# A change to a kernel

A Trainium2 kernel in Tile for eight cores. Each change is traced through the code before it is run; then its result is given, and at the end why.

## The inputs

From the reference program:

~~~python
kernel_name = 'mk_adj_resnorm_d1_adj_r2_8c29f2'
_drawn_inputs = setup_float32
def setup_float32(seed: int=0):
    np.random.seed(seed)
    _w = jnp.asarray
    def _rec_inputs():
        import jax
        import jax.numpy as jnp
        _gk = jax.random.key(0)
        x = -0.000929 + 1 * jax.random.normal(jax.random.fold_in(_gk, 1), (1354, 128), jnp.float32)
        _a = jax.random.bernoulli(jax.random.fold_in(_gk, 2), 0.00295421, (1354, 1354))
        _af = _a.astype(jnp.float32)
        adj = _af
        return (x, adj)
    x, adj = _rec_inputs()
    def _L0_gnn_setup():
        import jax, jax.numpy as jnp
        import numpy as np
        N = 4096
        F_IN = 128
        FILTERS = 128
        EDGE_PROB = 0.004
        key = jax.random.key(0)
        k_x, k_a, k_w1, k_w2, k_w3 = jax.random.split(key, 5)
        x = jax.random.normal(k_x, (N, F_IN), dtype=jnp.float32)
        A = (jax.random.uniform(k_a, (N, N)) < EDGE_PROB).astype(jnp.float32)
        scale = 1.0 / np.sqrt(F_IN)
        W1 = jax.random.normal(k_w1, (F_IN, FILTERS), dtype=jnp.float32) * scale
        W2 = jax.random.normal(k_w2, (F_IN, FILTERS), dtype=jnp.float32) * scale
        W3 = jax.random.normal(k_w3, (F_IN, FILTERS), dtype=jnp.float32) * scale
        return {'x': x, 'A': A, 'W1': W1, 'W2': W2, 'W3': W3}
    _L0_gnn_all = _L0_gnn_setup()
    _L0_gnn_in = {k: v for k, v in _L0_gnn_all.items() if k in ('W1', 'W2', 'W3')}
    del _L0_gnn_all
    return {'x': x, 'adj': adj, 'L0_gnn_W1': _L0_gnn_in['W1'], 'L0_gnn_W2': _L0_gnn_in['W2'], 'L0_gnn_W3': _L0_gnn_in['W3']}
def setup_float32(seed=0):
    import zlib
    import numpy as np
    out = dict(_drawn_inputs(seed))
    spreads = {}
    factors = {}
    for name, (base, spread) in spreads.items():
        noise = np.random.default_rng([zlib.crc32(name.encode()), seed]).standard_normal(out[name].shape)
        drawn = base * np.exp(spread * noise) if base else spread * noise
        out[name] = jnp.asarray(drawn.astype(out[name].dtype))
    for name, factor in factors.items():
        out[name] = (out[name] * factor).astype(out[name].dtype)
    return out
def setup_inputs():
    return {k: jnp.asarray(v).astype(jnp.bfloat16) for k, v in setup_float32(0).items()}
~~~

## The kernel

This version passes the check below.

~~~python
import concourse.bass as bass
from concourse import mybir
from concourse.masks import make_identity
N, F, C = 1354, 128, 8
J, Q = 11, 15
OWN = J * Q
MAIN = C * OWN
L = N - MAIN
M = MAIN // J
JS = ((0, 6), (6, 5))
KT = J + 1
SUB = (Q * 6, Q * 5)
NT = (SUB[0], L + SUB[1])
NO = (0, NT[0])
NN = sum(NT)
BASE = (0, L)
BF = mybir.dt.bfloat16
FP = mybir.dt.float32
PSUM = bass.MemoryType.PSUM
GROUPS = [list(range(C))]
def input_shard_spec():
    return {}
def kernel(tc, ins, outs):
    nc = tc.nc
    x, adj = ins["x"], ins["adj"]
    w = [ins["L0_gnn_W%d" % i] for i in (1, 2, 3)]
    out = outs[0]
    ACT = mybir.ActivationFunctionType
    ALU = mybir.AluOpType
    EN = mybir.EngineType
    with (
        tc.sbuf_pool(name="sb", bufs=1) as sb,
        tc.tile_pool(name="ptr", bufs=2, space=PSUM) as ptr,
        tc.tile_pool(name="pa", bufs=1, space=PSUM) as pa,
    ):
        wz = sb.tile([128, 512], BF, name="wz")
        nc.vector.memset(wz[:], 0.0)
        eps = sb.tile([128, 1], FP, name="eps")
        nc.vector.memset(eps[:], 9e-5)
        junk = sb.tile([128, 1], FP, name="junk")
        nc.scalar.activation(junk[:], eps[:], ACT.Sqrt)
        ident = sb.tile([128, 128], BF, name="ident")
        make_identity(nc, ident[:])
        ident3 = sb.tile([128, 128], BF, name="ident3")
        nc.vector.tensor_scalar_mul(ident3[:], ident[:], 3.0)
        ar = [sb.tile([NT[t], N], BF, name="ar%d" % t) for t in range(2)]
        xr = [sb.tile([NT[t], F], BF, name="xr%d" % t) for t in range(2)]
        xg = sb.tile([M, J, F], BF, name="xg")
        xl = sb.tile([L, F], BF, name="xl")
        wt = [sb.tile([F, F], BF, name="w%d" % i) for i in range(3)]
        def own(eng, src):
            off = nc.s_assert_within(eng.partition_id() * OWN, 0, MAIN - OWN)
            return src[bass.ds(off, OWN), :].rearrange("(q j) k -> q j k", j=J)
        def jrange(rows, t):
            j0, nj = JS[t]
            return rows[:, j0:j0 + nj, :]
        nc.sync.dma_start(out=ar[0][:], in_=jrange(own(nc.sync, adj), 0))
        nc.scalar.dma_start(out=xg[:], in_=x[0:MAIN, :].rearrange("(p j) f -> p j f", j=J))
        nc.scalar.dma_start(out=ar[1][L:NT[1], :], in_=jrange(own(nc.scalar, adj), 1))
        nc.gpsimd.dma_start(out=ar[1][0:L, :], in_=adj[MAIN:N, :])
        nc.gpsimd.dma_start(out=xl[:], in_=x[MAIN:N, :])
        nc.sync.dma_start(out=xr[0][:], in_=jrange(own(nc.sync, x), 0))
        nc.sync.dma_start(out=xr[1][L:NT[1], :], in_=jrange(own(nc.sync, x), 1))
        nc.sync.dma_start(out=xr[1][0:L, :], in_=x[MAIN:N, :])
        for i in range(3):
            nc.scalar.dma_start(out=wt[i][:], in_=w[i][:, :])
        gat = [[sb.tile([M, JS[t][1], F], BF, name="g%d_%d" % (s, t)) for t in range(2)] for s in range(3)]
        at = sb.tile([M, KT, NN], BF, name="at")
        y = [[sb.tile([NT[t], F], BF, name="y%d_%d" % (s, t)) for t in range(2)] for s in range(3)]
        yt = [sb.tile([F, NN], BF, name="yt%d" % s) for s in range(3)]
        def cols(t):
            return slice(NO[t], NO[t] + NT[t])
        pwarm = pa.tile([128, 512], FP, name="pwarm")
        def warm(n):
            for _ in range(n):
                nc.tensor.matmul(pwarm[:], wz[:, 0:128], wz[:], start=True, stop=True)
        with (
            tc.manual_schedule(engines={EN.PE}),
            tc.collective(
                replica_groups=GROUPS, sems=6,
                shared_outs=[gat[s][t][:] for s in range(3) for t in range(2)],
            ) as cc,
        ):
            def send(s, t):
                inc = cc.remote_dma_broadcast_einops(
                    gat[s][t][:], y[s][t][BASE[t]:NT[t], :], remote_sem=cc.sems[2 * s + t],
                    repeat="R (q j) f -> S (R q) j f", sizes={"j": JS[t][1]})
                cc.wait_inc(cc.sems[2 * s + t], inc, acquire=[gat[s][t][:]])
            warm(10)
            pl = pa.tile([L, NN], BF, name="misc")
            for t in range(2):
                for c, (j0, nj) in enumerate(JS):
                    p = ptr.tile([M, 6, 128], BF, name="ptr")
                    for j in range(j0, j0 + nj):
                        nc.tensor.transpose(p[:, j - j0, 0:NT[t]], ar[t][:, j:MAIN:J], ident[:NT[t], :NT[t]])
                    copy = nc.vector.tensor_copy if c == 0 else nc.scalar.copy
                    copy(at[:, j0:j0 + nj, cols(t)], p[:, 0:nj, 0:NT[t]])
                nc.tensor.transpose(pl[:, cols(t)], ar[t][:, MAIN:N], ident[:NT[t], :NT[t]])
            nc.vector.tensor_copy(at[0:L, J, :], pl[:])
            def ktiles(s):
                if s == 0:
                    tiles = [(slice(0, M), j, xg[:, j, :]) for j in range(J)]
                    return tiles + [(slice(0, L), J, xl[:])]
                tiles = [(slice(0, M), j, gat[s - 1][0][:, j, :]) for j in range(6)]
                tiles += [(slice(0, L), J, y[s - 1][1][0:L, :])]
                tiles += [(slice(0, M), 6 + j, gat[s - 1][1][:, j, :]) for j in range(5)]
                return tiles
            pf = [pa.tile([NT[t], F], FP, name="pf%d" % t) for t in range(2)]
            def own_part(s):
                p = pa.tile([F, NN], BF, name="misc")
                for t in range(2):
                    nc.tensor.transpose(p[:, cols(t)], y[s][t][:], ident[:NT[t], :NT[t]])
                nc.scalar.copy(yt[s][:], p[:])
                for t in range(2):
                    nc.tensor.matmul(pf[t][:], yt[s][:, cols(t)], wt[s][:], start=False, stop=False)
            for s in range(2):
                kt = ktiles(s)
                p = [pa.tile([NT[t], F], FP, name="acc%d" % t) for t in range(2)]
                if s == 0:
                    order = [(t, i) for t in range(2) for i in range(KT)]
                else:
                    order = [(t, i) for c in (range(0, 7), range(7, KT)) for t in range(2) for i in c]
                for t, i in order:
                    ks, j, rhs = kt[i]
                    nc.tensor.matmul(p[t][:], at[ks, j, cols(t)], rhs, start=(i == 0), stop=(i == KT - 1))
                    if i == KT - 1:
                        nc.vector.tensor_copy(y[s][t][:], p[t][:])
                        send(s, t)
                if s == 0:
                    for t in range(2):
                        nc.tensor.matmul(pf[t][:], ident3[:NT[t], :NT[t]], xr[t][:], start=True, stop=False)
                own_part(s)
            kt = ktiles(2)
            p3 = pa.tile([F, NN], FP, name="misc")
            for i, (ks, j, lhs) in enumerate(kt):
                nc.tensor.matmul(p3[:], lhs, at[ks, j, :], start=(i == 0), stop=(i == KT - 1))
            nc.vector.tensor_copy(yt[2][:, cols(0)], p3[:, cols(0)])
            nc.scalar.copy(yt[2][:, cols(1)], p3[:, cols(1)])
            for t in range(2):
                nc.tensor.matmul(pf[t][:], yt[2][:, cols(t)], wt[2][:], start=False, stop=True)
            for t in range(2):
                st = sb.tile([NT[t], 6], FP, name="st%d" % t)
                mv = sb.tile([NT[t], 2], FP, name="mv%d" % t)
                rs = sb.tile([NT[t], 1], FP, name="rs%d" % t)
                nc.vector.bn_stats(st[:], pf[t][:])
                nc.vector.bn_aggr(mv[:], st[:])
                nc.scalar.activation(rs[:], mv[:, 1:2], ACT.Sqrt, bias=eps[:NT[t], :])
                nc.vector.reciprocal(rs[:], rs[:])
                nc.vector.tensor_scalar(y[2][t][:], pf[t][:], mv[:, 0:1], rs[:], op0=ALU.subtract, op1=ALU.mult)
                send(2, t)
        om = out[0:MAIN, :].rearrange("(p j) f -> p j f", j=J)
        nc.scalar.dma_start(out=out[MAIN:N, :], in_=y[2][1][0:L, :])
        nc.sync.dma_start(out=om[:, 0:6, :], in_=gat[2][0][:])
        nc.scalar.dma_start(out=om[:, 6:11, :], in_=gat[2][1][:])
~~~

## The check

Each version is built for the chip and then run in the instruction-level simulator with its race detector on. The run must end, and the outputs must be finite and agree with the reference within bounds. A version can fail by a data race, a semaphore race, a deadlock, NaN or inf, wrong values, a read of memory that it has not written, or a refusal by the build. The simulator fills memory that was never written with NaN and refuses most reads of bytes that still belong to an earlier tile. Tile gives a tile its slot at its first write; tiles of one tag take their slots in the order in which the code first writes them, while other ready work may be reordered; a deadlock over slots is found when the kernel is built. The race detector takes semaphore waits and drains, with what follows from them, as order. Queue order serves between TensorE's matmuls and transposes, except in the row-tile case below; on another engine it does not order a compute instruction's write after an earlier compute instruction's read, whatever the distance. It also counts as data races, when nothing orders them, two engines on one PSUM bank and 32-partition quadrant, reads included; two matmuls from different row tiles of one tiling mode into one bank and quadrant; and two Pool instructions in which different Q7 cores both read or both write the same 16 partitions, the cores being counted from each operand's start partition. A wait on an engine's compute instruction covers its earlier compute instructions. Most reads of SBUF or PSUM bytes last written under another tensor's name are refused, padding included.

## Change 1, to the kernel above

~~~diff
--- before.py
+++ after.py
@@ -2,18 +2,19 @@
 from concourse import mybir
 from concourse.masks import make_identity
 N, F, C = 1354, 128, 8
-J, Q = 11, 15
-OWN = J * Q
-MAIN = C * OWN
+Q = 15
+M = C * Q
+J = (6, 5)
+MAIN = M * sum(J)
 L = N - MAIN
-M = MAIN // J
-JS = ((0, 6), (6, 5))
-KT = J + 1
-SUB = (Q * 6, Q * 5)
-NT = (SUB[0], L + SUB[1])
-NO = (0, NT[0])
-NN = sum(NT)
+R = (Q * J[0], Q * J[1])
 BASE = (0, L)
+AN = (R[0], L + R[1])
+OFF = (0, AN[0])
+W = OFF[1] + 128
+H = F // 2
+ARW = MAIN + 128
+FA = (1, 1)
 BF = mybir.dt.bfloat16
 FP = mybir.dt.float32
 PSUM = bass.MemoryType.PSUM
@@ -28,127 +29,162 @@
     ACT = mybir.ActivationFunctionType
     ALU = mybir.AluOpType
     EN = mybir.EngineType
+    AX = mybir.AxisListType
+    def jm(t):
+        return t[0:MAIN, :].rearrange("(j m) f -> m j f", m=M)
+    def span(c):
+        return slice(c * J[0], c * J[0] + J[c])
     with (
         tc.sbuf_pool(name="sb", bufs=1) as sb,
-        tc.tile_pool(name="ptr", bufs=2, space=PSUM) as ptr,
+        tc.tile_pool(name="ptr", bufs=3, space=PSUM) as ptr,
         tc.tile_pool(name="pa", bufs=1, space=PSUM) as pa,
     ):
         wz = sb.tile([128, 512], BF, name="wz")
         nc.vector.memset(wz[:], 0.0)
-        eps = sb.tile([128, 1], FP, name="eps")
-        nc.vector.memset(eps[:], 9e-5)
-        junk = sb.tile([128, 1], FP, name="junk")
-        nc.scalar.activation(junk[:], eps[:], ACT.Sqrt)
+        ar = [sb.tile([AN[t], ARW], BF, name="ar%d" % t) for t in range(2)]
+        xr = [sb.tile([AN[t], F], BF, name="xr%d" % t) for t in range(2)]
+        xg = [sb.tile([M, J[c], F], BF, name="xg%d" % c) for c in range(2)]
+        xl = sb.tile([128, F], BF, name="xl")
+        wt = [sb.tile([F, F], BF, name="w%d" % i) for i in range(3)]
+        wc = [sb.tile([F, F], BF, name="wc%d" % i) for i in range(3)]
+        at = [sb.tile([128, 6, W], BF, name="at%d" % c) for c in range(2)]
+        xt = sb.tile([F, W], BF, name="xt")
+        vt = [sb.tile([F, 128], BF, name="vt%d" % t) for t in range(2)]
+        gat = [[[sb.tile([M, J[t], H], BF, name="g%d_%d_%d" % (s, t, h)) for h in range(2)]
+                for t in range(2)] for s in range(2)]
+        y = [[[sb.tile([AN[t], H], BF, name="y%d_%d_%d" % (s, t, h)) for h in range(2)]
+              for t in range(2)] for s in range(2)]
+        yo = [sb.tile([AN[t], F], BF, name="yo%d" % t) for t in range(2)]
+        go = [sb.tile([C * J[t] * FA[t], Q // FA[t], F], BF, name="go%d" % t) for t in range(2)]
+        nc.vector.memset(xl[:], 0.0)
+        nc.scalar.dma_start(out=xg[0][:], in_=jm(x)[:, span(0), :])
+        nc.scalar.dma_start(out=ar[1][0:L, 0:N], in_=adj[MAIN:N, :])
+        base = nc.s_assert_within(nc.sync.partition_id() * Q, 0, M - Q)
+        def own(src, t):
+            return src[0:MAIN, :].rearrange("(j m) k -> j m k", m=M)[span(t), bass.ds(base, Q), :]
+        for t in range(2):
+            nc.sync.dma_start(out=ar[t][BASE[t]:AN[t], 0:N], in_=own(adj, t))
+        nc.sync.dma_start(out=xg[1][:], in_=jm(x)[:, span(1), :])
+        for t in range(2):
+            nc.sync.dma_start(out=xr[t][BASE[t]:AN[t], :], in_=own(x, t))
         ident = sb.tile([128, 128], BF, name="ident")
         make_identity(nc, ident[:])
+        nc.gpsimd.dma_start(out=xl[0:L, :], in_=x[MAIN:N, :])
+        nc.gpsimd.dma_start(out=xr[1][0:L, :], in_=x[MAIN:N, :])
+        for i in (2, 1, 0):
+            nc.gpsimd.dma_start(out=wt[i][:], in_=w[i][:, :])
+        junk = sb.tile([128, 1], FP, name="junk")
+        nc.vector.memset(junk[:], 1.0)
+        nc.scalar.activation(junk[:], junk[:], ACT.Square)
+        for t in range(2):
+            nc.vector.memset(ar[t][:, N:ARW], 0.0)
+            nc.vector.memset(at[t][:, :, OFF[1] + AN[1] - 1:W], 0.0)
+            nc.vector.memset(vt[t][:, AN[t] - AN[t] % 2:128], 0.0)
+        nc.vector.memset(xt[:, OFF[1] + AN[1] - 1:W], 0.0)
+        mones = sb.tile([128, 128], BF, name="mones")
+        nc.vector.memset(mones[:], -3.0 / F)
         ident3 = sb.tile([128, 128], BF, name="ident3")
         nc.vector.tensor_scalar_mul(ident3[:], ident[:], 3.0)
-        ar = [sb.tile([NT[t], N], BF, name="ar%d" % t) for t in range(2)]
-        xr = [sb.tile([NT[t], F], BF, name="xr%d" % t) for t in range(2)]
-        xg = sb.tile([M, J, F], BF, name="xg")
-        xl = sb.tile([L, F], BF, name="xl")
-        wt = [sb.tile([F, F], BF, name="w%d" % i) for i in range(3)]
-        def own(eng, src):
-            off = nc.s_assert_within(eng.partition_id() * OWN, 0, MAIN - OWN)
-            return src[bass.ds(off, OWN), :].rearrange("(q j) k -> q j k", j=J)
-        def jrange(rows, t):
-            j0, nj = JS[t]
-            return rows[:, j0:j0 + nj, :]
-        nc.sync.dma_start(out=ar[0][:], in_=jrange(own(nc.sync, adj), 0))
-        nc.scalar.dma_start(out=xg[:], in_=x[0:MAIN, :].rearrange("(p j) f -> p j f", j=J))
-        nc.scalar.dma_start(out=ar[1][L:NT[1], :], in_=jrange(own(nc.scalar, adj), 1))
-        nc.gpsimd.dma_start(out=ar[1][0:L, :], in_=adj[MAIN:N, :])
-        nc.gpsimd.dma_start(out=xl[:], in_=x[MAIN:N, :])
-        nc.sync.dma_start(out=xr[0][:], in_=jrange(own(nc.sync, x), 0))
-        nc.sync.dma_start(out=xr[1][L:NT[1], :], in_=jrange(own(nc.sync, x), 1))
-        nc.sync.dma_start(out=xr[1][0:L, :], in_=x[MAIN:N, :])
-        for i in range(3):
-            nc.scalar.dma_start(out=wt[i][:], in_=w[i][:, :])
-        gat = [[sb.tile([M, JS[t][1], F], BF, name="g%d_%d" % (s, t)) for t in range(2)] for s in range(3)]
-        at = sb.tile([M, KT, NN], BF, name="at")
-        y = [[sb.tile([NT[t], F], BF, name="y%d_%d" % (s, t)) for t in range(2)] for s in range(3)]
-        yt = [sb.tile([F, NN], BF, name="yt%d" % s) for s in range(3)]
-        def cols(t):
-            return slice(NO[t], NO[t] + NT[t])
+        for i in (2, 1, 0):
+            ws = sb.tile([F, 1], FP, name="ws%d" % i)
+            nc.vector.tensor_reduce(ws[:], wt[i][:], axis=AX.X, op=ALU.add)
+            nc.vector.tensor_scalar_mul(ws[:], ws[:], -1.0 / F)
+            nc.vector.tensor_scalar(wc[i][:], wt[i][:], ws[:], None, op0=ALU.add)
         pwarm = pa.tile([128, 512], FP, name="pwarm")
-        def warm(n):
+        def warm(n, width=128):
             for _ in range(n):
-                nc.tensor.matmul(pwarm[:], wz[:, 0:128], wz[:], start=True, stop=True)
+                nc.tensor.matmul(pwarm[:, 0:width], wz[:, 0:128], wz[:, 0:width], start=True, stop=True)
+        shared = [gat[s][t][h][:] for s in range(2) for t in range(2) for h in range(2)] + [go[t][:] for t in range(2)]
         with (
             tc.manual_schedule(engines={EN.PE}),
-            tc.collective(
-                replica_groups=GROUPS, sems=6,
-                shared_outs=[gat[s][t][:] for s in range(3) for t in range(2)],
-            ) as cc,
+            tc.collective(replica_groups=GROUPS, sems=len(shared), shared_outs=shared) as cc,
         ):
-            def send(s, t):
+            def bcast(sem, dst, src, pattern, **sizes):
                 inc = cc.remote_dma_broadcast_einops(
-                    gat[s][t][:], y[s][t][BASE[t]:NT[t], :], remote_sem=cc.sems[2 * s + t],
-                    repeat="R (q j) f -> S (R q) j f", sizes={"j": JS[t][1]})
-                cc.wait_inc(cc.sems[2 * s + t], inc, acquire=[gat[s][t][:]])
-            warm(10)
-            pl = pa.tile([L, NN], BF, name="misc")
+                    dst, src, remote_sem=cc.sems[sem], repeat=pattern, sizes=sizes)
+                cc.wait_inc(cc.sems[sem], inc, acquire=[dst])
+            def send(s, t, h):
+                bcast(4 * s + 2 * t + h, gat[s][t][h][:], y[s][t][h][BASE[t]:AN[t], :],
+                      "R (j q) f -> S (R q) j f", j=J[t])
+            warm(7, 512)
+            warm(2, 128)
             for t in range(2):
-                for c, (j0, nj) in enumerate(JS):
-                    p = ptr.tile([M, 6, 128], BF, name="ptr")
-                    for j in range(j0, j0 + nj):
-                        nc.tensor.transpose(p[:, j - j0, 0:NT[t]], ar[t][:, j:MAIN:J], ident[:NT[t], :NT[t]])
+                n = AN[t]
+                for c in range(2):
+                    p = ptr.tile([128, 6, 128], BF, name="ptr")
+                    for k in range(6):
+                        k0 = (6 * c + k) * M
+                        nc.tensor.transpose(p[:, k, 0:n], ar[t][:, k0:k0 + 128], ident[:n, :n])
                     copy = nc.vector.tensor_copy if c == 0 else nc.scalar.copy
-                    copy(at[:, j0:j0 + nj, cols(t)], p[:, 0:nj, 0:NT[t]])
-                nc.tensor.transpose(pl[:, cols(t)], ar[t][:, MAIN:N], ident[:NT[t], :NT[t]])
-            nc.vector.tensor_copy(at[0:L, J, :], pl[:])
-            def ktiles(s):
-                if s == 0:
-                    tiles = [(slice(0, M), j, xg[:, j, :]) for j in range(J)]
-                    return tiles + [(slice(0, L), J, xl[:])]
-                tiles = [(slice(0, M), j, gat[s - 1][0][:, j, :]) for j in range(6)]
-                tiles += [(slice(0, L), J, y[s - 1][1][0:L, :])]
-                tiles += [(slice(0, M), 6 + j, gat[s - 1][1][:, j, :]) for j in range(5)]
-                return tiles
-            pf = [pa.tile([NT[t], F], FP, name="pf%d" % t) for t in range(2)]
-            def own_part(s):
-                p = pa.tile([F, NN], BF, name="misc")
+                    copy(at[c][:, :, OFF[t]:OFF[t] + n], p[:, :, 0:n])
+            ks = [(c, k) for c in range(2) for k in range(6)]
+            last = (1, 5)
+            pv = [pa.tile([F, 128], FP, name="b%d" % t) for t in range(2)]
+            for t in range(2):
+                for c, k in ks:
+                    g, rows = (xl[:], 128) if (c, k) == last else (xg[c][:, k, :], M)
+                    nc.tensor.matmul(pv[t][:, 0:AN[t]], g, at[c][0:rows, k, OFF[t]:OFF[t] + AN[t]],
+                                     start=((c, k) == ks[0]), stop=((c, k) == ks[-1]))
+                nc.scalar.copy(vt[t][:, 0:AN[t]], pv[t][:, 0:AN[t]])
+                if t == 0:
+                    for u in range(2):
+                        p = ptr.tile([128, 6, 128], BF, name="ptr")
+                        nc.tensor.transpose(p[:, 0, 0:AN[u]], xr[u][:], ident[:AN[u], :AN[u]])
+                        nc.vector.tensor_copy(xt[:, OFF[u]:OFF[u] + AN[u]], p[:, 0, 0:AN[u]])
+            pu = [pa.tile([128, F], FP, name="a%d" % t) for t in range(2)]
+            for t in range(2):
+                nc.tensor.matmul(pu[t][:], xt[:, OFF[t]:OFF[t] + 128], wc[1][:], start=True, stop=False)
+            for t in range(2):
+                nc.tensor.matmul(pu[t][:], vt[t][:], wc[2][:], start=False, stop=True)
+                for h in range(2):
+                    nc.vector.tensor_copy(y[0][t][h][:], pu[t][0:AN[t], h * H:(h + 1) * H])
+                    send(0, t, h)
+            def product(s, p, closes, done):
+                def mm(c, h, t, ks, stop=False):
+                    for k in ks:
+                        g, rows = (y[s][1][h][:], AN[1]) if (c, k) == last else (gat[s][c][h][:, k, :], M)
+                        nc.tensor.matmul(p(t, h), at[c][0:rows, k, OFF[t]:OFF[t] + 128], g,
+                                         start=False, stop=(stop and k == ks[-1]))
+                for c, ks in ((1, (5,)), (0, range(6))):
+                    for h in range(2):
+                        for t in range(2):
+                            mm(c, h, t, ks)
+                for h in range(2):
+                    for t in range(2):
+                        mm(1, h, t, range(5), closes(h))
+                        done(t, h)
+            p2 = [[pa.tile([128, H], FP, name="b%d" % t) for t in range(2)],
+                  [ptr.tile([128, H], FP, name="ptr") for t in range(2)]]
+            for h in range(2):
                 for t in range(2):
-                    nc.tensor.transpose(p[:, cols(t)], y[s][t][:], ident[:NT[t], :NT[t]])
-                nc.scalar.copy(yt[s][:], p[:])
-                for t in range(2):
-                    nc.tensor.matmul(pf[t][:], yt[s][:, cols(t)], wt[s][:], start=False, stop=False)
-            for s in range(2):
-                kt = ktiles(s)
-                p = [pa.tile([NT[t], F], FP, name="acc%d" % t) for t in range(2)]
-                if s == 0:
-                    order = [(t, i) for t in range(2) for i in range(KT)]
+                    nc.tensor.matmul(p2[h][t][:], xt[:, OFF[t]:OFF[t] + 128], wc[0][:, h * H:(h + 1) * H],
+                                     start=True, stop=False)
+            pf = [pa.tile([128, F], FP, name="a%d" % t) for t in range(2)]
+            for t in range(2):
+                nc.tensor.matmul(pf[t][:], xt[:, OFF[t]:OFF[t] + 128], ident3[:], start=True, stop=False)
+                nc.tensor.matmul(pf[t][:], xt[:, OFF[t]:OFF[t] + 128], mones[:], start=False, stop=False)
+            def next_piece(t, h):
+                copy = nc.vector.tensor_copy if t == 0 else nc.scalar.copy
+                copy(y[1][t][h][:], p2[h][t][0:AN[t], :])
+                send(1, t, h)
+            product(0, lambda t, h: p2[h][t][:], lambda h: True, next_piece)
+            def finish(t, h):
+                if h == 0:
+                    return
+                n = AN[t]
+                sq = sb.tile([n, F], BF, name="sq%d" % t)
+                ss = sb.tile([n, 1], FP, name="ss%d" % t)
+                nc.scalar.activation(sq[:], pf[t][0:n, :], ACT.Square, scale=F ** -0.5, accum_out=ss[:])
+                nc.gpsimd.tensor_scalar(ss[:], ss[:], 9e-5, -0.5, op0=ALU.add, op1=ALU.pow)
+                if t == 0:
+                    nc.vector.tensor_scalar(yo[t][0:n, :], pf[t][0:n, :], ss[:], None, op0=ALU.mult)
                 else:
-                    order = [(t, i) for c in (range(0, 7), range(7, KT)) for t in range(2) for i in c]
-                for t, i in order:
-                    ks, j, rhs = kt[i]
-                    nc.tensor.matmul(p[t][:], at[ks, j, cols(t)], rhs, start=(i == 0), stop=(i == KT - 1))
-                    if i == KT - 1:
-                        nc.vector.tensor_copy(y[s][t][:], p[t][:])
-                        send(s, t)
-                if s == 0:
-                    for t in range(2):
-                        nc.tensor.matmul(pf[t][:], ident3[:NT[t], :NT[t]], xr[t][:], start=True, stop=False)
-                own_part(s)
-            kt = ktiles(2)
-            p3 = pa.tile([F, NN], FP, name="misc")
-            for i, (ks, j, lhs) in enumerate(kt):
-                nc.tensor.matmul(p3[:], lhs, at[ks, j, :], start=(i == 0), stop=(i == KT - 1))
-            nc.vector.tensor_copy(yt[2][:, cols(0)], p3[:, cols(0)])
-            nc.scalar.copy(yt[2][:, cols(1)], p3[:, cols(1)])
-            for t in range(2):
-                nc.tensor.matmul(pf[t][:], yt[2][:, cols(t)], wt[2][:], start=False, stop=True)
-            for t in range(2):
-                st = sb.tile([NT[t], 6], FP, name="st%d" % t)
-                mv = sb.tile([NT[t], 2], FP, name="mv%d" % t)
-                rs = sb.tile([NT[t], 1], FP, name="rs%d" % t)
-                nc.vector.bn_stats(st[:], pf[t][:])
-                nc.vector.bn_aggr(mv[:], st[:])
-                nc.scalar.activation(rs[:], mv[:, 1:2], ACT.Sqrt, bias=eps[:NT[t], :])
-                nc.vector.reciprocal(rs[:], rs[:])
-                nc.vector.tensor_scalar(y[2][t][:], pf[t][:], mv[:, 0:1], rs[:], op0=ALU.subtract, op1=ALU.mult)
-                send(2, t)
-        om = out[0:MAIN, :].rearrange("(p j) f -> p j f", j=J)
-        nc.scalar.dma_start(out=out[MAIN:N, :], in_=y[2][1][0:L, :])
-        nc.sync.dma_start(out=om[:, 0:6, :], in_=gat[2][0][:])
-        nc.scalar.dma_start(out=om[:, 6:11, :], in_=gat[2][1][:])
+                    nc.scalar.activation(yo[t][0:n, :], pf[t][0:n, :], ACT.Copy, scale=ss[:])
+                bcast(8 + t, go[t][:], yo[t][BASE[t]:n, :], "R (j q) f -> S (j R) q f", j=J[t])
+            product(1, lambda t, h: pf[t][:, h * H:(h + 1) * H], lambda h: h == 1, finish)
+        def orows(t):
+            r0 = M * J[0] * t
+            return out[r0:r0 + M * J[t], :].rearrange("(p b) f -> p b f", b=Q // FA[t])
+        nc.scalar.dma_start(out=out[MAIN:N, :], in_=yo[1][0:L, :])
+        nc.sync.dma_start(out=orows(0), in_=go[0][:])
+        nc.scalar.dma_start(out=orows(1), in_=go[1][:])
~~~

### Trace

1. The diff, in order.
 - Constants: M=120, J=(6,5), MAIN=1320, L=34, R=(90,75), BASE=(0,34), AN=(90,109), OFF=(0,90), W=218, H=64, ARW=1448, FA=(1,1). The node of core R becomes j*120+R*15+q.
 - `ptr` goes from 2 to 3 slots.
 - New tiles: padded `ar`, split `xg`, `xl` of 128 rows, `wc`, two `at`, `xt`, `vt`, half-width `gat` and `y`, `yo`, `go`.
 - Loads are redistributed, and pad memsets, `mones` and centred weights are added.
 - Semaphores go from 6 to 10.
 - The products are reassociated, and the PSUM tags become pwarm, b0, b1, a0, a1 and ptr.
 - The norm becomes Square plus a Pool `pow`, and the output goes through `go`.

2. Algebra. The old code forms 3x + AxW1 + A²xW2 + A³xW3 and normalises it. The new `pu` is x·wc[1] + (Ax)·wc[2], held as y[0]. `p2` is x·wc[0] + A·y[0], and `pf` is 3x − 3·mean(x) + A·y[1]. Expanded, that is the same sum with each W row centred.
 - `mones` holds −3/128, exact in bf16, and xtᵀ@mones gives −3·mean in every column.
 - Rows of `pf` therefore have mean zero up to rounding. Square with scale F^-0.5 accumulates the variance, and `pow` gives (var+9e-5)^-0.5, with the old eps. The values agree.

3. Is the node order consistent? `own(src, t)` takes j in span(t) and m in base..base+14, so `ar[0]` row is j*15+q, 90 rows; `ar[1]` rows 34..108 hold j=6..10. The base for core 7 is 105 = M−Q, inside the assertion.
 - Transpose tile (c,k) starts at (6c+k)*120: 0 first, 600 in the middle, 1320 last, ending at 1448 = ARW. Row m of at[c][:,k] is node (6c+k)*120+m.
 - `xg[c][:,k,:]` from "(j m) f -> m j f" uses that order.
 - "R (j q) f -> S (R q) j f" puts node (j, R*15+q) at gat[R*15+q, j].
 The orders match.

4. Does any read meet unwritten bytes? `ar` columns 0:1354 come from DMA (row 0..33 and 34..108 for t=1), and 1354:1448 from the memset.
 - `at` columns: copies write 0:90 and 90:199 over all 128 rows; the memset writes 198:218. Reads take 0:128 and 90:218, all covered. Column 198 is memset earlier in code than its copy, so Tile's write-after-write dependency keeps the data.
 - Rows 120..127 of tiles other than the last hold the next tile's columns, but those reads stop at M=120. In tile (1,5), rows 34..127 are transposed zeros.
 - `xt` has 0:199 plus memset 198:218. `vt[0]` has 0:90 plus 90:128; `vt[1]` has 0:109 plus 108:128, memset first.
 - `xl` is memset whole, then rows 0:34 loaded.
 - The last tile of `product` uses y[s][1][h] with 109 rows; rows 34..108 meet zero weights and are finite, so they contribute nothing.
 Every byte read has a writer.

5. PSUM. `ptr` takes 3 banks (1536 B each), and pwarm, b0, b1, a0, a1 take five: eight of eight.
 - `ptr` first writes: four transposes groups, two for `xr`, two for p2[1]. Slot reuse for the last pair waits on DVE or ScalarE copies already ahead in code. With PE in code order, no release depends on a later PE instruction.
 - Tag b0: `pv[0]` is last read by the vt copy, which precedes its reuse by p2. Tag a0: `pu[0]` is last read by the y[0] copies, before `pf[0]`.
 - An odd transpose of 109 zeroes a half-word at column 109, inside that k's 128-column stride.
 No slot cycle appears.

6. Accumulation groups. p2[h][t] each starts once with xt@wc[0], one bank each, then adds. For `pf[t]`, one start over 128 columns sets all bits; the mones matmul and the two half-width products add. Does the left half suffer, since `closes` is true only for h=1? `finish` returns at h=0, so both halves are complete when read.
 - Could TensorE collide with a reader? finish(0,1) reads `pf[0]` while PE writes `pf[1]`, another bank. Square on ScalarE and the multiply on DVE read `pf[0]` in turn, linked through `ss`.
 - Contraction rows 90, 109, 120 and 128 all exceed 64, so no narrow row tiles occur.

7. Engine legality. `nc.gpsimd.tensor_scalar(ss...)` reads and writes SBUF only; the PSUM reads are on DVE and ScalarE. It is in place on the same partitions from partition 0, so every core touches its own. The two `ss` tiles differ by name. ScalarE Copy takes a per-partition fp32 scale. `tensor_reduce` writes fp32 along the free axis. `mones`, `wc`, `yo` are bf16 in SBUF. `junk` is written by memset before Square. No DVE instruction has two SBUF tensor inputs.

8. Collectives. Indices 4s+2t+h run 0..7, and 8+t gives 8 and 9, ten entries of `shared`; each semaphore serves one send and one wait. Destinations are never reused, so no remote write meets an earlier tile. Each source `y` or `yo` is written once before its send. All cores send in the same code order, and each wait follows that same transfer's send, so no circular wait is visible.

9. The output. "R (j q) f -> S (j R) q f" puts core R's row (j,q) at go[j*8+R, q]. `go[0]` is [48,15,128], `go[1]` is [40,15,128]. `orows(0)` covers rows 0:720 as p=48, b=15: row p*15+q = j*120+R*15+q, correct; `orows(1)` covers 720:1320, p=40.
 - Destination partitions now step by 8 for one core, where they were contiguous. The Trainium skill's DMA page warns about partition steps in later dims; here j, the partition step, leads on the destination, while the source (j q) splits its partitions, as the old (q j) did. How the helper lowers this is not printed.

10. Weighing. Layout, zero padding, PSUM reuse and semaphores close on printed lines. The riskiest new access is the strided `go` broadcast, whose index arithmetic closes with `orows`; after it comes the padded last tile, closed by `nc.vector.memset(ar[t][:, N:ARW], 0.0)`. The expectation is that the run ends with agreeing values.

Verdict before the run: it passes the check (chance of passing: 77 in 100).

### Result

The version was refused by the build.

~~~text
AssertionError: tensor_scalar on nc.gpsimd: op0=add and op1=pow must each be one of bypass, add, subtract, mult, max, min, is_equal, is_gt, is_ge, is_le, is_lt, the Pool engine's TENSOR_SCALAR op set (neuron-cc: NCC_IXCG966 "Instruction engine check failed (Pool)"; a bit-vector op pair is a Vector-engine-only form there, NCC_IBIR766). not_equal and the bit-vector ops run on nc.vector.tensor_scalar; divide, pow, mod and abs_max on neither engine's tensor_scalar
~~~

## Trying a fix

The message refuses `tensor_scalar` on `nc.gpsimd` with `op0=add` and `op1=pow`. `add` is in its printed Pool set; `pow` is not, and the last clause says `pow` is on neither engine's `tensor_scalar`. The change brought the call into `finish`, where 9e-5 and -0.5 turn the variance in `ss` into a scale. It stands for the old `Sqrt` with bias `eps` followed by `reciprocal`. Moving the call to `nc.vector` would therefore be refused too. A repair has to supply (var + 9e-5)^-0.5 by other instructions, before both branches that scale by `ss`. The old pair does this in place and keeps the new Square reduction, with `eps` written once again. No other printed line uses `pow`; the other `tensor_scalar` calls use `add` or `mult`.

~~~diff
--- before.py
+++ after.py
@@ -76,4 +76,6 @@
         junk = sb.tile([128, 1], FP, name="junk")
         nc.vector.memset(junk[:], 1.0)
+        eps = sb.tile([128, 1], FP, name="eps")
+        nc.vector.memset(eps[:], 9e-5)
         nc.scalar.activation(junk[:], junk[:], ACT.Square)
         for t in range(2):
@@ -176,5 +178,6 @@
                 ss = sb.tile([n, 1], FP, name="ss%d" % t)
                 nc.scalar.activation(sq[:], pf[t][0:n, :], ACT.Square, scale=F ** -0.5, accum_out=ss[:])
-                nc.gpsimd.tensor_scalar(ss[:], ss[:], 9e-5, -0.5, op0=ALU.add, op1=ALU.pow)
+                nc.scalar.activation(ss[:], ss[:], ACT.Sqrt, bias=eps[:n, :])
+                nc.vector.reciprocal(ss[:], ss[:])
                 if t == 0:
                     nc.vector.tensor_scalar(yo[t][0:n, :], pf[t][0:n, :], ss[:], None, op0=ALU.mult)
~~~

Both calls have the operand forms of the passing kernel, and Tile orders Square, Sqrt, reciprocal and the scaling through `ss`. The patch adds one 4-byte column of SBUF and no PSUM, and TensorE's order is unchanged. The refusal came at `finish(0, 1)`, so the calls behind it, mainly the `go` broadcast with `(j R)` partitions and the output DMAs, may not have been built before. That hidden part is the main risk; the arithmetic and index order agree. Chance of passing: 77 in 100.

The patched version passed the check.

The run confirms that with `Sqrt` and `reciprocal` for the `pow` call the version builds and passes; it was not run on a chip. The patch cures the fault. It does not show that every line is needed. It gives up the one Pool `tensor_scalar` that the change adds: ScalarE and DVE do that step again. `junk` still activates `ACT.Square`; to activate `Sqrt` early, as the old kernel did, that line would change.

## Why change 1 failed

The rule that decides comes from the message: both ops of a tensor_scalar must be in the set of the engine that runs it, and `pow` is in neither engine's. The check concerns the op pair, so the [n, 1] shape, the dtype and the order of execution play no part. Before the change the lines were protected because no tensor_scalar carried the power: its op pair there was `subtract` and `mult`.

On a chip. The build refuses this version, so no program exists and nothing reaches a chip.

The trace in hindsight. Step 7 went wrong. It took up `nc.gpsimd.tensor_scalar(ss...)` and tested memory (SBUF only), in-place use and partitions, then closed. It never asked whether `pow` is an operation that Pool's tensor_scalar can perform; step 2 had already treated `pow` as plain arithmetic. The printed line is the only one with `pow` in either version, and the code it replaced used Sqrt and reciprocal. That was the place to stop. The exact op set came only with the message, but the question was visible in the code.

Step 10 then named the strided `go` broadcast as the riskiest new access. The patched version leaves that broadcast and the padded last tile as they were, and it passes.

Step 5 says that the last pair of `ptr` tiles waits on copies already ahead. With three slots the fourth transpose group and both `xr` tiles wait as well; the copies that free them also precede in code, so the conclusion stands.

To carry over. When a change adds a tensor_scalar, alters its ops or moves it to another engine, check each of op0 and op1 against the op set of the engine that runs it, besides memory and shape; `pow` is accepted on neither Pool nor the Vector engine there.
